# A change to a kernel

A Trainium2 kernel in raw Bass. Each change is traced through the code before it is run; then its result is given, and at the end why.

## The inputs

From the reference program:

~~~python
kernel_name = 'mk_adaln_d1_jaxref_r4_9dfe2f'
~~~

The reference program's inputs, by name, type and shape:

~~~text
L0_attn_x: float32 [4, 512, 512]
L0_attn_wq_down: float32 [512, 192]
L0_attn_wq_up: float32 [192, 2048]
L0_attn_wq_rope: float32 [192, 1024]
L0_attn_wkv_down: float32 [512, 128]
L0_attn_wk_up: float32 [128, 2048]
L0_attn_wv_up: float32 [128, 2048]
L0_attn_wk_rope: float32 [512, 64]
L0_attn_wo: float32 [2048, 512]
L0_ffn_router_w: float32 [16, 512]
L0_ffn_w_gate: float32 [16, 512, 352]
L0_ffn_w_up: float32 [16, 512, 352]
L0_ffn_w_down: float32 [16, 352, 512]
L0_ffn_sh_gate: float32 [512, 1408]
L0_ffn_sh_up: float32 [512, 1408]
L0_ffn_sh_down: float32 [1408, 512]
L0_ffn_sh_gate_w: float32 [512, 1]
L0_c: float32 [4, 512]
L0_wmod: float32 [512, 3072]
~~~

## The kernel

This version passes the check below. Parts that the changes do not touch are left out, as marked.

~~~python
from contextlib import ExitStack
import concourse.bass as bass
from concourse import mybir
F32 = mybir.dt.float32
F32R = mybir.dt.float32r
BF16 = mybir.dt.bfloat16
U32 = mybir.dt.uint32
I32 = mybir.dt.int32
ALU = mybir.AluOpType
ACT = mybir.ActivationFunctionType
AX = mybir.AxisListType
P = 128
B, L, H = 4, 512, 512
NH, HD, RD = 16, 128, 64
QR, KVR = 192, 128
E, TOPK, IM, ISH = 16, 4, 352, 1408
N = B * L
KC = H // P
TT = L // P
NT = N // P
# ... lines 21 to 25 left out
HG = 4
NG = NH // HG
# ... lines 28 to 30 left out
RW = E + 1
TS = 256
TILES = N * TOPK // TS + E
CHUNKS = TILES * TS // P
IC = [(0, 128), (128, 128), (256, 96)]
NI = len(IC)
WIDTH = [max(256, (i + 1) * P) for i in range(TT)]
def r32(ap):
    return ap.bitcast(F32)
# ... lines 40 to 43 left out
def hold(eng, sem, value, passed):
    eng.wait_ge(sem, value)
    eng.sem_inc(passed, 1)
def setup_block(nc, t, d):
    with ExitStack() as ctx:
        def sb(name, shape, dt=F32):
            return ctx.enter_context(nc.sbuf_tensor(name, shape, dt))
        def sem(name):
            return ctx.enter_context(nc.semaphore(name))
# ... lines 53 to 72 left out
        ps = ctx.enter_context(nc.psum_tensor("ps_setup", [P, 8, 512], F32))
# ... lines 74 to 80 left out
        wo_loaded = [sem(f"wo_loaded{quarter}") for quarter in range(NG)]
# ... lines 82 to 110 left out
        def load_wo(sp, quarter):
            first = quarter * HG
            sp.dma_start(wo[:, first % (2 * HG):first % (2 * HG) + HG, :],
                         d["wo"].rearrange("(h p) n -> p h n", p=HD)[:, first:first + HG, :]).then_inc(
                wo_loaded[quarter], 16)
        @block.sync
        def _(sp):
# ... lines 118 to 127 left out
            for h in range(NH):
# ... lines 129 to 131 left out
                sp.dma_start(r32(d["head_w"][h]), r32(head_w[:, h % 2, :, :].rearrange("p s c -> p (s c)"))).then_inc(
# ... lines 133 to 136 left out
            for par in range(2):
                sp.wait_ge(head_stored[par], 16 * NH // 2)
# ... lines 139 to 157 left out
        def _(act):
# ... lines 159 to 171 left out
            for dst, src, at, width in pieces:
                act.dma_start(down_raw[:, :, dst:dst + width], src[:, :, at:at + width]).then_inc(down_loaded, 16)
            act.dma_start(rw_row[0:E, :], d["router_w"]).then_inc(router_loaded, 16)
            act.dma_start(rw_row[E:RW, :], d["sh_gate_w"].rearrange("n a -> a n")).then_inc(router_loaded, 16)
            for name in ("rope_q", "rope_kc", "rope_ks"):
                act.dma_start(t[name][:, :], d[name]).then_inc(tables_loaded, 16)
            for h in range(NH):
# ... lines 179 to 182 left out
                nc.scalar.activation(head_w[:, h % 2, 2, :], ps[:, M_PS[h % 2], P:2 * P], ACT.Copy).then_inc(m_hi, 1)
                act.wait_ge(o_mm, h + 1)
                nc.scalar.activation(t["wo_hi"][:, h, :], ps[:, O_PS[h % 2], :], ACT.Copy).then_inc(o_hi, 1)
# ... lines 186 to 193 left out
        def turn(pe, h):
            if h % (NH // 2) == 0:
                pe.wait_ge(up_loaded[h // (NH // 2)], 64)
            if h >= 2:
                pe.wait_ge(turned_copied, h - 1)
            cols = slice(h * HD, (h + 1) * HD)
            bank = T_PS[h % 2]
            ident = t["ident"]
            nc.tensor.transpose(ps[:, bank, 0:P], wq_up[:, cols], ident[:, :])
            nc.tensor.transpose(ps[:, bank, P:P + QX], wq_up1[:, cols], ident[0:QX, 0:QX])
            nc.tensor.transpose(ps[:, bank, P + QX:2 * P], wq_up1[:, cols], ident[0:QX, 0:QX])
            nc.tensor.transpose(ps[:, bank, 2 * P:3 * P], wk_up[:, cols], ident[:, :])
            nc.tensor.transpose(ps[:, bank, 3 * P:4 * P], wv_up[:, cols], ident[:, :]).then_inc(turned, 1)
        @block.tensor
        def _(pe):
# ... lines 209 to 215 left out
            for h in range(NH):
# ... lines 217 to 226 left out
                if h % HG == 0:
                    pe.wait_ge(wo_loaded[h // HG], 16)
# ... lines 229 to 253 left out
        def split_products(dve, h):
            dve.wait_ge(m_hi, h + 1)
            nc.vector.tensor_tensor(head_w[:, h % 2, 1, :], ps[:, M_PS[h % 2], 0:P], r32(head_w[:, h % 2, 0, :]),
                                    ALU.subtract).then_inc(m_lo, 1)
            nc.vector.tensor_tensor(head_w[QX:P, h % 2, 2, :], ps[QX:P, M_PS[h % 2], P:2 * P],
                                    r32(head_w[QX:P, h % 2, 2, :]), ALU.subtract).then_inc(m_lo, 1)
            dve.wait_ge(rope_hi, h + 1)
            for half in range(2):
                out = slice(half * RD, (half + 1) * RD)
                nc.vector.tensor_tensor(head_w[QX:P, h % 2, 5, out], wqr1[QX:P, h * RD:(h + 1) * RD],
                                        r32(head_w[QX:P, h % 2, 5, out]), ALU.subtract).then_inc(rope1_lo, 1)
            dve.wait_ge(o_hi, h + 1)
            nc.vector.tensor_tensor(t["wo_lo"][:, h, :], ps[:, O_PS[h % 2], :], r32(t["wo_hi"][:, h, :]),
                                    ALU.subtract).then_inc(o_lo, 1)
        def take_mod(dve, j):
# ... lines 269 to 281 left out
            nc.vector.scalar_tensor_tensor(gate_abs[:, :], gate_row[:, :], -1.0, gate_row[:, :],
                                           ALU.mult, ALU.max).then_inc(gate_step, 1)
            nc.vector.tensor_scalar(gate_sgn[:, :], gate_row[:, :], 0.0, 2.0, ALU.is_ge,
                                    ALU.mult).then_inc(gate_step, 1)
# ... lines 286 to 288 left out
            nc.vector.scalar_tensor_tensor(mod_rows[:, half, :], gate_sgn[:, :], -1.0, gate_abs[:, :],
                                           ALU.add, ALU.mult).then_inc(gates_ready, 1)
        @block.vector
        def _(dve):
# ... lines 293 to 296 left out
            nc.vector.reciprocal(c_silu[:, :], c_silu[:, :]).then_inc(c_step, 1)
            dve.wait_ge(c_step, 2)
            nc.vector.tensor_tensor(c_silu[:, :], c_row[:, :], c_silu[:, :], ALU.mult).then_inc(c_step, 1)
# ... lines 300 to 305 left out
            for h in range(NH):
# ... lines 307 to 314 left out
                if h == NMOD + 1:
                    dve.wait_ge(router_mm, 1)
                    nc.vector.tensor_copy(t["router_T"][:, :, :].rearrange("p k e -> p (k e)"),
                                          ps[:, R_PS, 0:KC * RW]).then_inc(router_ready, 1)
# ... lines 319 to 322 left out
                if 2 <= h <= KC + 1:
                    dve.wait_ge(down_hi, h - 1)
                    nc.vector.tensor_tensor(t["down_lo"][:, h - 2, :], down_raw[:, h - 2, :],
                                            r32(t["down_hi"][:, h - 2, :]), ALU.subtract).then_inc(down_lo, 1)
            split_products(dve, NH - 1)
def attention_block(nc, t, d):
    with ExitStack() as ctx:
        def sb(name, shape, dt=F32):
            return ctx.enter_context(nc.sbuf_tensor(name, shape, dt))
        def sem(name):
# ... lines 333 to 347 stand in the diff
        q0_lo = sb("q0_lo", [P, L], F32R)
        q1_hi2 = sb("q1_hi2", [P, L], F32R)
        q1_lo = sb("q1_lo", [QX, L], F32R)
        kv_hi = sb("kv_hi", [P, L], F32R)
        kv_lo = sb("kv_lo", [P, L], F32R)
        kr_hi = sb("kr_hi", [P, L], F32R)
        kr_lo = sb("kr_lo", [P, L], F32R)
# ... lines 355 to 358 left out
        mod2 = r32(qc_hi[:, :, :])
        qc_lo = sb("qc_lo", [P, 2, L], F32R)
        qr_full = sb("qr_full", [P, L])
        qr_hi = sb("qr_hi", [P, 2, L], F32R)
        qr_lo = sb("qr_lo", [P, 2, L], F32R)
        mx = sb("mx", [P, 2, TT])
        nmx = sb("nmx", [P, 2, TT])
        sums = sb("sums", [P, 2, TT])
# ... lines 367 to 372 stand in the diff
        PROJ = [0, 1, 6, 7, 2]
        x_loaded = sem("x_loaded")
        ga_loaded = sem("ga_loaded")
        head_loaded = [sem(f"head_loaded{par}") for par in range(2)]
        x1_stored = sem("x1_stored")
        h2_stored = sem("h2_stored")
        mod_loaded = sem("mod_loaded")
        scaled_ready = sem("scaled_ready")
        rows_ready = sem("rows_ready")
        stats_ready = sem("stats_ready")
        mv_ready = sem("mv_ready")
# ... lines 384 to 390 stand in the diff
        h_hi_ready = sem("h_hi_ready")
        h_lo_ready = sem("h_lo_ready")
        proj_mm = sem("proj_mm")
        lat_hi = sem("lat_hi")
        lat_lo = sem("lat_lo")
        kv_full_ready = sem("kv_full_ready")
        kr_parts = sem("kr_parts")
# ... lines 398 to 400 left out
        zeros_ready = sem("zeros_ready")
        passed = {name: sem(f"passed_{name}") for name in ("sp", "pool", "dve", "act")}
        qr_mm = sem("qr_mm")
        qc_mm = sem("qc_mm")
        qr_full_ready = sem("qr_full_ready")
        qr_hi_ready = sem("qr_hi_ready")
        qr_lo_ready = sem("qr_lo_ready")
        qc_hi_ready = sem("qc_hi_ready")
        qc_lo_ready = sem("qc_lo_ready")
# ... lines 410 to 412 left out
        exp_done = sem("exp_done")
# ... lines 414 to 417 left out
        pt_lo_ready = sem("pt_lo_ready")
        ctx_mm = sem("ctx_mm")
        ctx_hi_ready = sem("ctx_hi_ready")
        ctx_lo_ready = sem("ctx_lo_ready")
        out_mm = sem("out_mm")
        gated_ready = sem("gated_ready")
# ... lines 424 to 430 stand in the diff
                for semaphore in seeded:
                    pool.sem_inc(semaphore, 1)
        def after(eng, semaphore, n):
            eng.wait_ge(semaphore, n + 1)
        block = ctx.enter_context(nc.Block())
        def steps(eng, b, step):
            step(b, 0, 0, first=True)
            with eng.Fori(0, NG - 1) as g:
# ... lines 439 to 445 stand in the diff
        def _(sp):
            def batch(b, last=False):
                hold(sp, gated_ready, 1 + b * (NG * TT), passed["sp"])
                sp.dma_start(ga_b[:, :], d["mod_rows"][bass.ds(b, 1), 0, :].to_broadcast([P, H])).then_inc(ga_loaded, 16)
                for h in range(2):
                    hold(sp, qc_mm, 1 + at_head(b, 0), passed["sp"])
                    sp.dma_start(r32(head_w[:, h, :, :].rearrange("p s c -> p (s c)")),
                                 r32(d["head_w"][h])).then_inc(head_loaded[h], 16)
                hold(sp, x1_stored, 1 + b * 16, passed["sp"])
                sp.dma_start(xt[:, :, :], d["x"][bass.ds(b, 1)].rearrange("a (t p) n -> p (a t) n", p=P)).then_inc(
                    x_loaded, 16)
                with sp.Fori(1, NH // 2) as pair:
                    for h in range(2):
                        hold(sp, qc_mm, 1 + at_head(b, pair * 2 + (h - 1)), passed["sp"])
# ... lines 460 to 469 stand in the diff
                                 ).then_inc(mod_loaded, 16)
                hold(sp, x_added, b * (NG * TT) + NG * TT, passed["sp"])
                sp.dma_start(d["x1"][bass.ds(b, 1)].rearrange("a (t p) n -> p (a t) n", p=P),
# ... lines 473 to 480 stand in the diff
            sp.dma_start(xn[:, :, :], d["x"][0].rearrange("(t p) n -> p t n", p=P)).then_inc(xn_loaded, 16)
            with sp.Fori(0, B - 1) as b:
# ... lines 483 to 504 stand in the diff
                    for tile in range(TT):
                        done = at_head(b, k) - HG + tile
# ... lines 507 to 539 stand in the diff
            def probs_high(b, k, i):
                done = at_head(b, k) * TT
                act.wait_ge(probs_T, done + (i + 1))
                if i == 0:
                    after(act, ctx_mm, at_head(b, k))
                nc.scalar.activation(pt_hi[:, 0:i + 1, i * P:(i + 1) * P],
                                     ps[:, PT, 0:(i + 1) * P].rearrange("p (k q) -> p k q", q=P),
                                     ACT.Copy).then_inc(pt_hi_ready, 1)
            def exps(b, k, par, i):
                act.wait_ge(nmx_ready, at_head(b, k) * TT + (i + 1))
# ... lines 550 to 556 stand in the diff
                    if not first:
                        probs_high(b, k - 1, i)
                    if not tail:
                        exps(b, k, j % 2, i)
                if not first:
                    after(act, ctx_mm, at_head(b, k))
# ... lines 563 to 572 stand in the diff
                act.wait_ge(v_T, b + 1)
# ... lines 574 to 592 stand in the diff
            def queries(b, k, par):
                n = at_head(b, k)
                pe.wait_ge(head_loaded[par], n * 8 + (16 - 8 * par))
                for bank, slot, mm, free in ((QRP, 3, qr_mm, qr_full_ready), (QC, 0, qc_mm, qc_lo_ready)):
# ... lines 597 to 603 left out
            def score(b, k, par, i, first):
                n = at_head(b, k)
                if i == 0:
                    after(pe, qc_lo_ready, n + 1)
                    after(pe, qr_lo_ready, n + 1)
                after(pe, exp_done, n * TT if first else n * TT + (i + 1 - TT))
# ... lines 610 to 626 left out
            def context(b, k):
# ... lines 628 to 632 left out
                for c in range(1, TT):
                    first_q = min(c, TT - 2) * P
                    three(nc, ps[:, CT, first_q:], v_hi[:, c, :], v_lo[:, c, :], pt_hi[:, c, first_q:],
                          pt_lo[:, c, first_q:], False, False)
                nc.tensor.matmul(ps[:, CT, :], v_lo[:, 0, :], pt_hi[:, 0, :], start=False,
                                 stop=True).then_inc(ctx_mm, 1)
            def project_out(b, k):
                n = at_head(b, k)
                after(pe, ctx_lo_ready, n)
                for tile in range(TT):
                    bank = PT + tile % 2
                    if tile >= 2:
                        after(pe, gated_ready, n - HG + (tile - 1))
                    for j in range(HG):
                        q = slice(tile * P, (tile + 1) * P)
                        head = bass.ds(k + (j - HG), 1) if not isinstance(k, int) else slice(k + j - HG, k + j - HG + 1)
                        w_hi, w_lo = (t[w][:, head, :].rearrange("p a n -> p (a n)") for w in ("wo_hi", "wo_lo"))
                        nc.tensor.matmul(ps[:, bank, :], ctx_hi[:, j, q], w_hi, start=(j == 0), stop=False)
                        nc.tensor.matmul(ps[:, bank, :], ctx_hi[:, j, q], w_lo, start=False, stop=False)
# ... lines 652 to 658 stand in the diff
                    if not first:
                        turn_probs(b, k - 1, (j - 1) % 2, i, after_out=(j == 1 and i == 0))
                    if not tail:
                        score(b, k, j % 2, i, first)
                if not first:
# ... lines 664 to 674 stand in the diff
                    cols = slice(m * P, (m + 1) * P)
                    for c in range(KC):
                        last = three(nc, ps[:, bank, :], t["down_hi"][:, c, cols], t["down_lo"][:, c, cols],
                                     h_hi[:, c, :], h_lo[:, c, :], c == 0, c == KC - 1)
# ... lines 679 to 742 stand in the diff
                n = at_head(b, k)
                dve.wait_ge(qr_mm, n + 1)
                after(dve, qr_lo_ready, n)
                nc.vector.tensor_tensor(qr_full[:, :], ps[:, QRP, :], t["rope_q"][:, :], ALU.mult).then_inc(
                    qr_full_ready, 1)
                after(dve, qr_full_ready, n + 1)
                nc.vector.tensor_copy(qr_hi[:, par, :], qr_full[:, :]).then_inc(qr_hi_ready, 1)
                dve.wait_ge(qc_hi_ready, n + 1)
                low(qc_lo[:, par, :], ps[:, QC, :], qc_hi[:, par, :], qc_lo_ready)
            def probs_low(b, k, i):
                dve.wait_ge(pt_hi_ready, at_head(b, k) * TT + (i + 1))
                out = (slice(None), slice(0, i + 1), slice(i * P, (i + 1) * P))
                low(pt_lo[out], ps[:, PT, 0:(i + 1) * P].rearrange("p (k q) -> p k q", q=P), pt_hi[out],
                    pt_lo_ready)
            def maxima(b, k, par, i):
                done = at_head(b, k) * TT
                dve.wait_ge(scores_mm, done + (i + 1))
                nc.vector.reduce_max(mx[:, par, i:i + 1], ps[:, S0 + i, 0:(i + 1) * P], AX.X).then_inc(mx_ready, 1)
                dve.wait_ge(mx_ready, done + (i + 1))
                nc.vector.tensor_scalar(nmx[:, par, i:i + 1], mx[:, par, i:i + 1], -SCALE, None,
                                        ALU.mult).then_inc(nmx_ready, 1)
            def normalize(b, k, par, i):
                done = at_head(b, k) * TT
                after(dve, exp_done, done + (i + 1))
                nc.vector.reciprocal(rsum[:, par, i:i + 1], sums[:, par, i:i + 1]).then_inc(rsum_ready, 1)
# ... lines 768 to 774 stand in the diff
                    if not first:
                        probs_low(b, k - 1, i)
                    if not tail:
                        maxima(b, k, j % 2, i)
                        if i > 0:
# ... lines 780 to 788 stand in the diff
                        after(dve, out_mm, done + 1)
                        if tile >= 2:
                            dve.wait_ge(x_added, done - 1)
                        nc.vector.tensor_tensor(gated[:, tile % 2, :], ps[:, PT + tile % 2, :], ga_b[:, :],
# ... lines 793 to 820 stand in the diff
                dve.wait_ge(ga_loaded, b * 16 + 16)
# ... lines 822 to 828 stand in the diff
            return outer.enter_context(nc.sbuf_tensor(name, shape, dt))
        t = {"logits": sb("logits", [P, NT, RW])}
        with ExitStack() as attn:
            def sa(name, shape, dt=F32):
                t[name] = attn.enter_context(nc.sbuf_tensor(name, shape, dt))
            sa("ident", [P, P])
            sa("eps", [P, 1])
# ... lines 836 to 838 left out
            sa("rope_kc", [P, L])
            sa("rope_ks", [P, L])
            sa("mod", [P, B, 2 * KC])
            sa("router_T", [P, KC, RW])
# ... lines 843 to 857 left out
        "before": np.tile(np.tril(np.ones((E, E), np.float32), -1).reshape(1, -1), (P, 1)),
# ... lines 859 to 869 left out
def route_block(nc, t, d):
    with ExitStack() as ctx:
        def sb(name, shape, dt=F32):
            return ctx.enter_context(nc.sbuf_tensor(name, shape, dt))
        def sem(name):
            return ctx.enter_context(nc.semaphore(name))
        expert_ids = sb("expert_ids", [P, E])
        before = sb("before", [P, E, E])
# ... lines 878 to 883 left out
        probs = sb("router_probs", [P, NT, E])
# ... lines 885 to 903 left out
        ps = ctx.enter_context(nc.psum_tensor("ps_route", [P, 2, 512], F32))
# ... lines 905 to 929 left out
        def _(act):
# ... lines 931 to 933 left out
            nc.scalar.activation(probs[:, :, :], probs[:, :, :], ACT.Exp).then_inc(exp_ready, 1)
# ... lines 935 to 942 left out
        def _(dve):
            done = [0]
            def step(ins):
                done[0] += 1
                ins.then_inc(step_done, 1)
                dve.wait_ge(step_done, done[0])
# ... lines 949 to 952 left out
            nc.vector.tensor_tensor(probs[:, :, :], logits, wide(top_logit[:, :]), ALU.subtract).then_inc(
# ... lines 954 to 976 left out
            nc.vector.tensor_tensor(member[:, :, :], member[:, :, :], chosen[:, 3, :, :], ALU.add).then_inc(
# ... lines 978 to 1012 left out
def shared_block(nc, t, d):
    with ExitStack() as ctx:
        def sb(name, shape, dt=F32):
            return ctx.enter_context(nc.sbuf_tensor(name, shape, dt))
        def sem(name):
            return ctx.enter_context(nc.semaphore(name))
        acc = t["acc"]
        h_hi = sb("h2_hi", [P, KC, N], F32R)
        h_lo = sb("h2_lo", [P, KC, N], F32R)
# ... lines 1022 to 1031 left out
        ps = ctx.enter_context(nc.psum_tensor("ps_shared", [P, 8, 512], F32))
# ... lines 1033 to 1047 left out
        def _(sp):
# ... lines 1049 to 1054 left out
            for part, name in ((h_hi, "h2_hi"), (h_lo, "h2_lo")):
                for b in range(B):
                    cols = slice(b * L, (b + 1) * L)
                    sp.dma_start(r32(part[:, :, cols]), r32(d[name][:, :, cols].rearrange("c p n -> p c n"))).then_inc(
# ... lines 1059 to 1062 left out
        def _(pool):
# ... lines 1064 to 1068 left out
            for s in range(NS):
# ... lines 1070 to 1076 left out
                nc.gpsimd.tensor_tensor(dn_lo[:, par, :, :], dn_raw[:, :, :], r32(dn_hi[:, par, :, :]),
                                        ALU.subtract).then_inc(w_lo_ready, 1)
                for tb in range(B):
                    for i, (_, rows) in enumerate(IC):
                        m = (s * B + tb) * NI + i
                        pool.wait_ge(act_hi_ready, m + 1)
                        nc.gpsimd.tensor_tensor(act_lo[0:rows, i, :], act_full[0:rows, m % 2, :],
                                                r32(act_hi[0:rows, i, :]), ALU.subtract).then_inc(act_lo_ready, 1)
# ... lines 1085 to 1088 left out
        def _(act):
            for m in range(NS * B * NI):
                i, (_, rows) = m % NI, IC[m % NI]
                act.wait_ge(up_mm, m + 1)
                nc.scalar.activation(silu[0:rows, m % 2, :], ps[0:rows, 2 * (m % 2), :], ACT.Silu).then_inc(
# ... lines 1094 to 1097 left out
                nc.scalar.activation(act_hi[0:rows, i, :], act_full[0:rows, m % 2, :], ACT.Copy).then_inc(
# ... lines 1099 to 1129 left out
        def _(dve):
            for s in range(NS):
# ... lines 1132 to 1139 left out
                for tb in range(B):
                    for i, (_, rows) in enumerate(IC):
# ... lines 1142 to 1145 left out
                        nc.vector.tensor_tensor(act_full[0:rows, m % 2, :], silu[0:rows, m % 2, :],
                                                ps[0:rows, 2 * (m % 2) + 1, :], ALU.mult).then_inc(act_full_ready, 1)
                    for i in range(TT):
                        tile = tb * TT + i
                        done = s * B * TT + tile
                        dve.wait_ge(down_mm, done + 1)
                        weight = t["shared_weight"][:, tile:tile + 1]
                        if s == 0:
                            nc.vector.tensor_scalar(acc[:, tile, :], ps[:, Y + i, :], weight, None,
                                                    ALU.mult).then_inc(y_added, 1)
                        else:
                            dve.wait_ge(y_added, done - B * TT + 1)
                            nc.vector.scalar_tensor_tensor(acc[:, tile, :], ps[:, Y + i, :], weight, acc[:, tile, :],
                                                           ALU.mult, ALU.add).then_inc(y_added, 1)
def routed_block(nc, t, d):
    with ExitStack() as ctx:
        def sb(name, shape, dt=F32):
            return ctx.enter_context(nc.sbuf_tensor(name, shape, dt))
        def sem(name):
            return ctx.enter_context(nc.semaphore(name))
# ... lines 1166 to 1171 left out
        h_hi = sb("h_tile_hi", [P, KC, TS], F32R)
        h_lo = sb("h_tile_lo", [P, KC, TS], F32R)
# ... lines 1174 to 1184 left out
        ps = ctx.enter_context(nc.psum_tensor("ps_routed", [P, 8, 512], F32))
# ... lines 1186 to 1197 left out
        h_hi_ready = sem("h_tile_hi_ready")
        h_lo_ready = sem("h_tile_lo_ready")
# ... lines 1200 to 1206 left out
        passed = {name: sem(f"passed2_{name}") for name in ("sp", "pool")}
        seeded = (gu_lo_ready, dn_lo_ready, turned, h_lo_ready, act_full_ready, act_lo_ready, down_mm,
                  y_ready, *y_stored)
        with nc.Block() as seeds:
            @seeds.gpsimd
            def _(pool):
                for semaphore in seeded:
                    pool.sem_inc(semaphore, 2)
        def after(eng, semaphore, n):
            eng.wait_ge(semaphore, n + 2)
        block = ctx.enter_context(nc.Block())
        def tiles(eng, body):
# ... lines 1219 to 1240 left out
        def _(pool):
            def gather(j, par):
# ... lines 1243 to 1248 left out
                for s in range(S):
                    nc.gpsimd.indirect_dma_start(
                        rows_in[:, par, s, :], None, d["h2_rows"],
                        bass.IndirectOffsetOnAxis(ap=index[:, par, 2 * s:2 * s + 1], axis=0)).then_inc(gathered[par], 16)
            def gu_low(j, par, c):
                pool.wait_ge(gu_hi_ready, j * KC + (c + 1))
                ins = nc.gpsimd.tensor_tensor(gu_lo[:, par, c, :], gu_raw[:, par, c, :], r32(gu_hi[:, par, c, :]),
# ... lines 1256 to 1258 left out
            def act_low(j, i):
                rows = IC[i][1]
# ... lines 1261 to 1311 left out
        def _(pe):
            def turn(j, par):
                pe.wait_ge(gathered[par], of_parity(j, par, 16 * S))
                after(pe, h_lo_ready, (j - 1) * 2 + 2)
                for c in range(KC):
                    for s in range(S):
                        at = (c % 2) * TS + s * P
                        last = nc.tensor.transpose(ps[:, T + c // 2, at:at + P],
                                                   rows_in[:, par, s, c * P:(c + 1) * P], ident[:, :])
                last.then_inc(turned, 1)
# ... lines 1322 to 1347 left out
        def _(dve):
# ... lines 1349 to 1357 left out
            def h_low(j):
                for half in range(2):
                    dve.wait_ge(h_hi_ready, j * 2 + (half + 1))
                    out = (slice(None), slice(2 * half, 2 * half + 2))
                    nc.vector.tensor_tensor(h_lo[out].rearrange("p c n -> p (c n)"), ps[:, T + half, :],
                                            r32(h_hi[out].rearrange("p c n -> p (c n)")),
                                            ALU.subtract).then_inc(h_lo_ready, 1)
            def activate(j, i):
                rows = IC[i][1]
# ... lines 1367 to 1394 left out
def combine_block(nc, t, d):
    with ExitStack() as ctx:
        def sb(name, shape, dt=F32):
            return ctx.enter_context(nc.sbuf_tensor(name, shape, dt))
        def sem(name):
            return ctx.enter_context(nc.semaphore(name))
# ... lines 1401 to 1410 left out
        def tokens(ap, b):
# ... lines 1412 to 1449 left out
        def sb(name, shape, dt=F32):
            t[name] = ctx.enter_context(nc.sbuf_tensor(name, shape, dt))
# ... lines 1452 to 1477 left out
def expert_layout(inputs):
    import numpy as np
    part = {k: np.asarray(inputs[f"L0_ffn_{k}"]) for k in ("w_gate", "w_up", "w_down", "sh_gate", "sh_up", "sh_down")}
# ... lines 1481 to 1503 left out
~~~

## The check

Each version is built for the chip and then run in the instruction-level simulator with its race detector on. The run must end, and the outputs must be finite and agree with the reference within bounds. A version can fail by a data race, a semaphore race, a deadlock, NaN or inf, wrong values, a read of memory that it has not written, or a refusal by the build. The simulator fills memory that was never written with NaN and refuses most reads of bytes that still belong to an earlier tile.

## Change 1, to the kernel above

~~~diff
--- before.py
+++ after.py
@@ -333,15 +333,16 @@
             return ctx.enter_context(nc.semaphore(name))
         xt = sb("xt", [P, TT, H])
         probs = sb("probs", [P, 2, TT, L])
-        normed, full = probs[:, 1, :, :], probs[:, 0, :, :]
+        full1 = rows = probs[:, 1, :, :]
+        full2 = probs[:, 0, :, :]
         xn = sb("xn", [P, TT, H])
         ctx_hi = sb("ctx_hi", [P, HG, L], F32R)
         ctx_lo = sb("ctx_lo", [P, HG, L], F32R)
-        h_hi, h_lo = ctx_hi, ctx_lo
+        h2_hi, h2_lo = ctx_hi, ctx_lo
         stats = sb("stats", [P, TT, 6])
-        mv = sb("mv", [P, TT, 2])
-        std = sb("std", [P, TT])
-        rstd = sb("rstd", [P, TT])
+        mv = sb("mv", [P, 2, TT, 2])
+        std = sb("std", [P, 2, TT])
+        rstd = sb("rstd", [P, 2, TT])
         mod_b = sb("mod_b", [P, 2 * KC])
         ga_b = sb("ga_b", [P, H])
         q0_hi = sb("q0_hi", [P, L], F32R)
@@ -367,6 +368,7 @@
         rsum = sb("rsum", [P, 2, TT])
         pt_hi = sb("pt_hi", [P, TT, L], F32R)
         pt_lo = sb("pt_lo", [P, TT, L], F32R)
+        h_hi, h_lo = pt_hi, pt_lo
         gated = sb("gated", [P, 2, H])
         ps = ctx.enter_context(nc.psum_tensor("ps_attn", [P, 8, 512], F32))
         QC, QRP, S0, PT, CT = 0, 1, 2, 6, 7
@@ -384,7 +386,8 @@
         xn_loaded = sem("xn_loaded")
         std_ready = sem("std_ready")
         rstd_ready = sem("rstd_ready")
-        normed_ready = sem("normed_ready")
+        xn_ready = sem("xn_ready")
+        rows_stored = sem("rows_stored")
         normed_T = sem("normed_T")
         mod_ready = sem("mod_ready")
         full_ready = sem("full_ready")
@@ -424,7 +427,7 @@
         x_added = sem("x_added")
         logits_mm = sem("logits_mm")
         logits_ready = sem("logits_ready")
-        seeded = (x1_stored, gated_ready, qc_mm, h2_stored, qr_full_ready, qc_lo_ready, exp_done, pt_lo_ready, ctx_lo_ready, logits_ready, logits_mm, h_lo_ready, qr_lo_ready, ctx_mm, out_mm)
+        seeded = (x1_stored, gated_ready, qc_mm, h2_stored, rows_stored, qr_full_ready, qc_lo_ready, exp_done, pt_lo_ready, ctx_lo_ready, logits_ready, logits_mm, h_lo_ready, qr_lo_ready, ctx_mm, out_mm)
         with nc.Block() as seeds:
             @seeds.gpsimd
             def _(pool):
@@ -439,7 +442,7 @@
                 for j in range(1, HG + 1):
                     step(b, g * HG + j, j)
             for j in range(1, HG + 1):
-                step(b, (NG - 1) * HG + j, j, last=(j >= HG - 1), tail=(j == HG))
+                step(b, (NG - 1) * HG + j, j, last=(j >= HG - 1), tail=(j == HG), ending=True)
         def at_head(b, k):
             return b * NH + k
         @block.sync
@@ -460,10 +463,9 @@
                         sp.dma_start(r32(head_w[:, h, :, :].rearrange("p s c -> p (s c)")),
                                      r32(d["head_w"][bass.ds(pair * 2 + h, 1)].rearrange("a p s -> (a p) s"))
                                      ).then_inc(head_loaded[h], 16)
-                if not last:
-                    hold(sp, normed_T, b * (2 * KC) + KC, passed["sp"])
-                    sp.dma_start(xn[:, :, :], d["x"][bass.ds(b + 1, 1)].rearrange("a (t p) n -> p (a t) n", p=P)
-                                 ).then_inc(xn_loaded, 16)
+                hold(sp, normed_T, b * (2 * KC) + KC, passed["sp"])
+                sp.dma_start(xn[:, :, :], d["x"][bass.ds(0 if last else b + 1, 1)].rearrange(
+                    "a (t p) n -> p (a t) n", p=P)).then_inc(xn_loaded, 16)
                 hold(sp, scores_mm, b * (NH * TT) + NH * TT, passed["sp"])
                 for row in range(2):
                     sp.dma_start(mod2[:, row, :], d["mod_rows"][bass.ds(b, 1), 2 + row, :].to_broadcast([P, H])
@@ -473,8 +475,8 @@
                              xt[:, :, :]).then_inc(x1_stored, 16)
                 hold(sp, rows_ready, b * TT + TT, passed["sp"])
                 sp.dma_start(d["h2_rows"][bass.ds(b * L, L)].rearrange("(t p) n -> p t n", p=P),
-                             normed[:, :, :]).then_inc(h2_stored, 16)
-                for part, ready, name in ((h_hi, h_hi_ready, "h2_hi"), (h_lo, h_lo_ready, "h2_lo")):
+                             rows).then_inc(rows_stored, 16)
+                for part, ready, name in ((h2_hi, h_hi_ready, "h2_hi"), (h2_lo, h_lo_ready, "h2_lo")):
                     hold(sp, ready, (ready is h_lo_ready) + b * (2 * KC) + 2 * KC, passed["sp"])
                     sp.dma_start(r32(d[name][:, :, bass.ds(b * L, L)].rearrange("c p n -> p c n")),
                                  r32(part[:, :, :])).then_inc(h2_stored, 16)
@@ -483,22 +485,26 @@
                 batch(b)
             batch(B - 1, last=True)
             after(sp, x1_stored, 16 * B)
-            after(sp, h2_stored, 48 * B)
+            after(sp, rows_stored, 16 * B)
+            after(sp, h2_stored, 32 * B)
         @block.gpsimd
         def _(pool):
-            nc.gpsimd.memset(r32(pt_hi[:, TT - 1, (TT - 2) * P:(TT - 1) * P]), 0.0).then_inc(zeros_ready, 1)
-            nc.gpsimd.memset(r32(pt_lo[:, TT - 1, (TT - 2) * P:(TT - 1) * P]), 0.0).then_inc(zeros_ready, 1)
-            def h_lows(r):
+            def normalize_xn(done):
+                hold(pool, rstd_ready, done, passed["pool"])
+                for i in range(TT):
+                    nc.gpsimd.tensor_scalar(xn[:, i, :], xn[:, i, :], mv[:, 0, i, 0:1], rstd[:, 0, i:i + 1],
+                                            ALU.subtract, ALU.mult).then_inc(xn_ready, 1)
+            def h_lows(r, lo, full, hi):
                 for c in range(1, KC, 2):
                     pool.wait_ge(h_hi_ready, r * KC + (c + 1))
-                    nc.gpsimd.tensor_tensor(h_lo[:, c, :], full[:, c, :], r32(h_hi[:, c, :]),
+                    nc.gpsimd.tensor_tensor(lo[:, c, :], full[:, c, :], r32(hi[:, c, :]),
                                             ALU.subtract).then_inc(h_lo_ready, 1)
             def rope_low(b, k, par):
                 n = at_head(b, k)
                 pool.wait_ge(qr_hi_ready, n + 1)
                 nc.gpsimd.tensor_tensor(qr_lo[:, par, :], qr_full[:, :], r32(qr_hi[:, par, :]),
                                         ALU.subtract).then_inc(qr_lo_ready, 1)
-            def step(b, k, j, first=False, last=False, tail=False):
+            def step(b, k, j, first=False, last=False, tail=False, ending=False):
                 if not last:
                     rope_low(b, k + 1, (j + 1) % 2)
                 if j == HG and not tail:
@@ -507,33 +513,31 @@
                         after(pool, gated_ready, done + 1)
                         nc.gpsimd.tensor_tensor(xt[:, tile, :], xt[:, tile, :], gated[:, tile % 2, :],
                                                 ALU.add).then_inc(x_added, 1)
+            normalize_xn(1)
             with pool.Fori(0, B) as b:
-                after(pool, h2_stored, b * 48)
-                h_lows(b * 2)
+                h_lows(b * 2, h_lo, full1, h_hi)
                 pool.wait_ge(kr_parts, b * 2 + 2)
-                nc.gpsimd.tensor_tensor(full[:, 3, :], full[:, 1, :], full[:, 2, :], ALU.add).then_inc(
+                nc.gpsimd.tensor_tensor(full1[:, 3, :], full1[:, 1, :], full1[:, 2, :], ALU.add).then_inc(
                     kr_full_ready, 1)
                 pool.wait_ge(lat_hi, b * 5 + 5)
-                nc.gpsimd.tensor_tensor(kr_lo[:, :], full[:, 3, :], r32(kr_hi[:, :]), ALU.subtract).then_inc(
+                nc.gpsimd.tensor_tensor(kr_lo[:, :], full1[:, 3, :], r32(kr_hi[:, :]), ALU.subtract).then_inc(
                     kr_lo_ready, 1)
+                for part in (pt_hi, pt_lo):
+                    nc.gpsimd.memset(r32(part[:, TT - 1, (TT - 2) * P:(TT - 1) * P]), 0.0).then_inc(zeros_ready, 1)
                 rope_low(b, 0, 0)
                 steps(pool, b, step)
-                for i in range(TT):
-                    pool.wait_ge(scaled_ready, b * TT + (i + 1))
-                    nc.gpsimd.tensor_tensor(normed[:, i, :], normed[:, i, :], mod2[:, 0, :], ALU.add).then_inc(
-                        rows_ready, 1)
-                h_lows(b * 2 + 1)
+                normalize_xn(b * (1 + TT) + 2)
+                h_lows(b * 2 + 1, h2_lo, full2, h2_hi)
         @block.scalar
         def _(act):
-            def deviations(r):
-                for i in range(TT):
-                    act.wait_ge(mv_ready, r * TT + (i + 1))
-                    nc.scalar.activation(std[:, i:i + 1], mv[:, i, 1:2], ACT.Sqrt, bias=t["eps"][:, :]).then_inc(
-                        std_ready, 1)
-            def h_highs(r):
+            def deviation(norm, tiles, done):
+                act.wait_ge(mv_ready, done)
+                nc.scalar.activation(std[:, norm, tiles], mv[:, norm, tiles, 1], ACT.Sqrt, bias=t["eps"][:, :]
+                                     ).then_inc(std_ready, 1)
+            def h_highs(r, hi, full):
                 for c in range(KC):
                     act.wait_ge(full_ready, r * KC + (c + 1))
-                    nc.scalar.activation(h_hi[:, c, :], full[:, c, :], ACT.Copy).then_inc(h_hi_ready, 1)
+                    nc.scalar.activation(hi[:, c, :], full[:, c, :], ACT.Copy).then_inc(h_hi_ready, 1)
             def query_high(b, k, par):
                 after(act, qc_mm, at_head(b, k) + 1)
                 nc.scalar.activation(qc_hi[:, par, :], ps[:, QC, :], ACT.Copy).then_inc(qc_hi_ready, 1)
@@ -550,7 +554,7 @@
                 nc.scalar.activation(probs[:, par, i, 0:(i + 1) * P], ps[:, S0 + i, 0:(i + 1) * P], ACT.Exp,
                                      bias=nmx[:, par, i:i + 1], scale=SCALE,
                                      accum_out=sums[:, par, i:i + 1]).then_inc(exp_done, 1)
-            def step(b, k, j, first=False, last=False, tail=False):
+            def step(b, k, j, first=False, last=False, tail=False, ending=False):
                 for i in range(TT):
                     if i == TT - 1 and not last:
                         query_high(b, k + 1, (j + 1) % 2)
@@ -563,10 +567,9 @@
                     if j == 1:
                         after(act, out_mm, at_head(b, k) - 1)
                     nc.scalar.activation(ctx_hi[:, j - 1, :], ps[:, CT, :], ACT.Copy).then_inc(ctx_hi_ready, 1)
+            deviation(0, slice(0, TT), TT)
             with act.Fori(0, B) as b:
-                deviations(b * 2)
-                after(act, h2_stored, b * 48)
-                h_highs(b * 2)
+                h_highs(b * 2, h_hi, full1)
                 for m, (out, bank) in enumerate(((q0_hi[:, :], 0), (q1_hi2[:, :], 1), (kv_hi[:, :], 6))):
                     act.wait_ge(proj_mm, b * 5 + (m + 1))
                     nc.scalar.activation(out, ps[:, bank, :], ACT.Copy).then_inc(lat_hi, 1)
@@ -574,19 +577,22 @@
                 nc.scalar.activation(v_hi[:, :, :].rearrange("p t c -> p (t c)"), ps[:, 3, :], ACT.Copy).then_inc(
                     lat_hi, 1)
                 act.wait_ge(kr_full_ready, b + 1)
-                nc.scalar.activation(kr_hi[:, :], full[:, 3, :], ACT.Copy).then_inc(lat_hi, 1)
+                nc.scalar.activation(kr_hi[:, :], full1[:, 3, :], ACT.Copy).then_inc(lat_hi, 1)
                 query_high(b, 0, 0)
+                after(act, h2_stored, b * 32)
                 steps(act, b, step)
-                deviations(b * 2 + 1)
-                h_highs(b * 2 + 1)
+                deviation(0, slice(0, TT), b * (2 * TT) + 2 * TT)
+                for i in range(TT):
+                    deviation(1, slice(i, i + 1), b * (2 * TT) + 2 * TT + (i + 1))
+                h_highs(b * 2 + 1, h2_hi, full2)
                 hold(act, logits_mm, 1 + b + 1, passed["act"])
                 nc.scalar.activation(t["logits"][:, bass.ds(b * TT, TT), :].rearrange("p t e -> p (t e)"),
                                      ps[:, PT, 0:TT * RW], ACT.Copy).then_inc(logits_ready, 1)
         @block.tensor
         def _(pe):
-            def turn(rows, i):
+            def turn(tokens, i):
                 for c in range(KC):
-                    ins = nc.tensor.transpose(ps[:, S0 + c, i * P:(i + 1) * P], rows[:, i, c * P:(c + 1) * P],
+                    ins = nc.tensor.transpose(ps[:, S0 + c, i * P:(i + 1) * P], tokens[:, i, c * P:(c + 1) * P],
                                               t["ident"][:, :])
                     if i == TT - 1:
                         ins.then_inc(normed_T, 1)
@@ -652,7 +658,7 @@
                         last = nc.tensor.matmul(ps[:, bank, :], ctx_lo[:, j, q], w_hi, start=False,
                                                 stop=(j == HG - 1))
                     last.then_inc(out_mm, 1)
-            def step(b, k, j, first=False, last=False, tail=False):
+            def step(b, k, j, first=False, last=False, tail=False, ending=False):
                 for i in range(TT):
                     if i == TT - 1 and not last:
                         queries(b, k + 1, (j + 1) % 2)
@@ -664,11 +670,10 @@
                     context(b, k - 1)
                 if j == HG:
                     project_out(b, k)
-            pe.wait_ge(zeros_ready, 2)
+            for i in range(TT):
+                pe.wait_ge(xn_ready, i + 1)
+                turn(xn, i)
             with pe.Fori(0, B) as b:
-                for i in range(TT):
-                    pe.wait_ge(normed_ready, b * (2 * TT) + (i + 1))
-                    turn(xn, i)
                 after(pe, h_lo_ready, b * (2 * KC) + KC)
                 after(pe, logits_ready, b)
                 for m, bank in enumerate(PROJ):
@@ -679,64 +684,77 @@
                     last.then_inc(proj_mm, 1)
                 pe.wait_ge(kv_full_ready, b + 1)
                 for i in range(TT):
-                    last = nc.tensor.transpose(ps[:, 3, i * P:(i + 1) * P], full[:, 0, i * P:(i + 1) * P],
+                    last = nc.tensor.transpose(ps[:, 3, i * P:(i + 1) * P], full1[:, 0, i * P:(i + 1) * P],
                                                t["ident"][:, :])
                 last.then_inc(v_T, 1)
                 pe.wait_ge(lat_lo, b * 4 + 2)
                 queries(b, 0, 0)
                 pe.wait_ge(lat_lo, b * 4 + 4)
                 pe.wait_ge(kr_lo_ready, b + 1)
+                pe.wait_ge(zeros_ready, b * 2 + 2)
                 steps(pe, b, step)
                 for i in range(TT):
                     pe.wait_ge(rows_ready, b * TT + (i + 1))
-                    turn(normed, i)
+                    turn(rows, i)
                 pe.wait_ge(full_ready, b * (2 * KC) + 2 * KC)
+                for i in range(TT):
+                    pe.wait_ge(xn_ready, b * TT + (TT + i + 1))
+                    turn(xn, i)
                 after(pe, gated_ready, b * (NG * TT) + NG * TT)
                 for i in range(TT):
                     for c in range(KC):
-                        last = nc.tensor.matmul(ps[:, PT, i * RW:(i + 1) * RW], full[:, c, i * P:(i + 1) * P],
+                        last = nc.tensor.matmul(ps[:, PT, i * RW:(i + 1) * RW], full2[:, c, i * P:(i + 1) * P],
                                                 t["router_T"][:, c, :], start=(c == 0), stop=(c == KC - 1))
                 last.then_inc(logits_mm, 1)
         @block.vector
         def _(dve):
-            def statistics(src, n, i):
+            def statistics(src, norm, i, n):
                 nc.vector.bn_stats(stats[:, i, :], src[:, i, :]).then_inc(stats_ready, 1)
                 hold(dve, stats_ready, n + (i + 1), passed["dve"])
-                nc.vector.bn_aggr(mv[:, i, :], stats[:, i, :]).then_inc(mv_ready, 1)
-            def normalize_rows(out, src, n, i):
-                dve.wait_ge(std_ready, n + (i + 1))
-                nc.vector.reciprocal(rstd[:, i:i + 1], std[:, i:i + 1]).then_inc(rstd_ready, 1)
-                dve.wait_ge(rstd_ready, n + (i + 1))
-                nc.vector.tensor_scalar(out[:, i, :], src[:, i, :], mv[:, i, 0:1], rstd[:, i:i + 1],
-                                        ALU.subtract, ALU.mult).then_inc(normed_ready, 1)
-            def h_low(r, c):
+                nc.vector.bn_aggr(mv[:, norm, i, :], stats[:, i, :]).then_inc(mv_ready, 1)
+            def inverse(norm, tiles, done):
+                dve.wait_ge(std_ready, done)
+                nc.vector.reciprocal(rstd[:, norm, tiles], std[:, norm, tiles]).then_inc(rstd_ready, 1)
+            def h_low(r, c, lo, full, hi):
                 dve.wait_ge(h_hi_ready, r * KC + (c + 1))
-                nc.vector.tensor_tensor(h_lo[:, c, :], full[:, c, :], r32(h_hi[:, c, :]), ALU.subtract).then_inc(
+                nc.vector.tensor_tensor(lo[:, c, :], full[:, c, :], r32(hi[:, c, :]), ALU.subtract).then_inc(
                     h_lo_ready, 1)
-            def take_turned(r, second):
-                after(dve, h_lo_ready, r * KC)
+            def take_first(b):
                 for c in range(KC):
-                    dve.wait_ge(normed_T, r * KC + (c + 1))
-                    if second:
-                        nc.vector.tensor_copy(full[:, c, :], ps[:, S0 + c, :]).then_inc(full_ready, 1)
-                    else:
-                        nc.vector.tensor_scalar(full[:, c, :], ps[:, S0 + c, :], mod_b[:, KC + c:KC + c + 1],
-                                                mod_b[:, c:c + 1], ALU.mult, ALU.add).then_inc(full_ready, 1)
+                    dve.wait_ge(normed_T, b * (2 * KC) + (c + 1))
+                    nc.vector.tensor_scalar(full1[:, c, :], ps[:, S0 + c, :], mod_b[:, KC + c:KC + c + 1],
+                                            mod_b[:, c:c + 1], ALU.mult, ALU.add).then_inc(full_ready, 1)
+                    if c == 1:
+                        after(dve, h_lo_ready, b * (2 * KC))
                     if c % 2 == 1:
-                        h_low(r, c - 1)
+                        h_low(b * 2, c - 1, h_lo, full1, h_hi)
+            def take_second(b):
+                for c in range(KC):
+                    dve.wait_ge(normed_T, b * (2 * KC) + (KC + c + 1))
+                    nc.vector.tensor_copy(full2[:, c, :], ps[:, S0 + c, :]).then_inc(full_ready, 1)
+                    if c == 1:
+                        after(dve, h_lo_ready, b * (2 * KC) + KC)
+                    if c % 2 == 1:
+                        h_low(b * 2 + 1, c - 1, h2_lo, full2, h2_hi)
             def finish_rows(b, tile):
-                n, done = (b * 2 + 1) * TT, (b * NH + NH) - HG + tile
+                at = b * (2 * TT) + 2 * TT
+                done = (b * NH + NH) - HG + tile
                 after(dve, gated_ready, done + 1)
                 nc.vector.tensor_tensor(xt[:, tile, :], xt[:, tile, :], gated[:, tile % 2, :], ALU.add).then_inc(
                     x_added, 1)
                 dve.wait_ge(x_added, done + 1)
-                statistics(xt, n, tile)
-                normalize_rows(normed, xt, n, tile)
+                statistics(xt, 1, tile, at)
+                dve.wait_ge(mv_ready, at + (tile + 1))
                 if tile == 0:
                     dve.wait_ge(mod_loaded, b * 32 + 32)
-                dve.wait_ge(normed_ready, n + (tile + 1))
-                nc.vector.tensor_tensor(normed[:, tile, :], normed[:, tile, :], mod2[:, 1, :], ALU.mult).then_inc(
-                    scaled_ready, 1)
+                nc.vector.scalar_tensor_tensor(rows[:, tile, :], xt[:, tile, :], mv[:, 1, tile, 0:1], mod2[:, 1, :],
+                                               ALU.subtract, ALU.mult).then_inc(scaled_ready, 1)
+                done = b * (1 + TT) + (2 + tile + 1)
+                inverse(1, slice(tile, tile + 1), done)
+                dve.wait_ge(rstd_ready, done)
+                dve.wait_ge(scaled_ready, b * TT + (tile + 1))
+                nc.vector.scalar_tensor_tensor(rows[:, tile, :], rows[:, tile, :], rstd[:, 1, tile:tile + 1],
+                                               mod2[:, 0, :], ALU.mult, ALU.add).then_inc(rows_ready, 1)
             def low(out, bank, hi, ready):
                 nc.vector.tensor_tensor(out, bank, r32(hi), ALU.subtract).then_inc(ready, 1)
             def query_rope(b, k, par):
@@ -768,7 +786,7 @@
                 dve.wait_ge(rsum_ready, done + (i + 1))
                 nc.vector.tensor_scalar(probs[:, par, i, 0:(i + 1) * P], probs[:, par, i, 0:(i + 1) * P],
                                         rsum[:, par, i:i + 1], None, ALU.mult).then_inc(probs_ready, 1)
-            def step(b, k, j, first=False, last=False, tail=False):
+            def step(b, k, j, first=False, last=False, tail=False, ending=False):
                 for i in range(TT):
                     if i == TT - 1 and not last:
                         query_rope(b, k + 1, (j + 1) % 2)
@@ -780,9 +798,16 @@
                             normalize(b, k, j % 2, i - 1)
                 if not tail:
                     normalize(b, k, j % 2, TT - 1)
+                if ending and not tail and j >= HG - 2:
+                    if j == HG - 2:
+                        dve.wait_ge(xn_loaded, b * 16 + 32)
+                    for i in range((j - HG + 2) * TT // 2, (j - HG + 3) * TT // 2):
+                        statistics(xn, 0, i, b * (2 * TT) + TT)
                 if not first:
                     dve.wait_ge(ctx_hi_ready, at_head(b, k))
                     low(ctx_lo[:, j - 1, :], ps[:, CT, :], ctx_hi[:, j - 1, :], ctx_lo_ready)
+                if tail:
+                    inverse(0, slice(0, TT), b * (1 + TT) + 2)
                 if j == HG:
                     for tile in range(TT):
                         done = at_head(b, k) - HG + tile
@@ -793,28 +818,26 @@
                                                 ALU.mult).then_inc(gated_ready, 1)
                         if tail:
                             finish_rows(b, tile)
+            dve.wait_ge(xn_loaded, 16)
+            for i in range(TT):
+                statistics(xn, 0, i, 0)
+            inverse(0, slice(0, TT), 1)
             with dve.Fori(0, B) as b:
                 nc.vector.tensor_copy(mod_b[:, :], t["mod"][:, bass.ds(b, 1), :].rearrange("p a k -> p (a k)")
                                       ).then_inc(mod_ready, 1)
                 dve.wait_ge(mod_ready, b + 1)
-                dve.wait_ge(xn_loaded, b * 16 + 16)
-                for i in range(TT):
-                    statistics(xn, b * (2 * TT), i)
-                for i in range(TT):
-                    normalize_rows(xn, xn, b * (2 * TT), i)
-                after(dve, logits_mm, b)
-                after(dve, h2_stored, b * 48)
-                take_turned(b * 2, False)
+                after(dve, rows_stored, b * 16)
+                take_first(b)
                 dve.wait_ge(lat_hi, b * 5 + 1)
                 low(q0_lo[:, :], ps[:, 0, :], q0_hi[:, :], lat_lo)
                 dve.wait_ge(lat_hi, b * 5 + 2)
                 low(q1_lo[:, :], ps[0:QX, 1, :], q1_hi2[0:QX, :], lat_lo)
                 dve.wait_ge(lat_hi, b * 5 + 3)
-                nc.vector.tensor_copy(full[:, 0, :], ps[:, 6, :]).then_inc(kv_full_ready, 1)
+                nc.vector.tensor_copy(full1[:, 0, :], ps[:, 6, :]).then_inc(kv_full_ready, 1)
                 low(kv_lo[:, :], ps[:, 6, :], kv_hi[:, :], lat_lo)
                 dve.wait_ge(proj_mm, b * 5 + 5)
-                nc.vector.tensor_tensor(full[:, 1, :], ps[:, 7, :], t["rope_kc"][:, :], ALU.mult).then_inc(kr_parts, 1)
-                nc.vector.tensor_tensor(full[:, 2, :], ps[:, 2, :], t["rope_ks"][:, :], ALU.mult).then_inc(kr_parts, 1)
+                nc.vector.tensor_tensor(full1[:, 1, :], ps[:, 7, :], t["rope_kc"][:, :], ALU.mult).then_inc(kr_parts, 1)
+                nc.vector.tensor_tensor(full1[:, 2, :], ps[:, 2, :], t["rope_ks"][:, :], ALU.mult).then_inc(kr_parts, 1)
                 dve.wait_ge(lat_hi, b * 5 + 4)
                 low(v_lo[:, :, :].rearrange("p t c -> p (t c)"), ps[:, 3, :], v_hi[:, :, :].rearrange("p t c -> p (t c)"),
                     lat_lo)
@@ -822,7 +845,7 @@
                 dve.wait_ge(x_loaded, b * 16 + 16)
                 query_rope(b, 0, 0)
                 steps(dve, b, step)
-                take_turned(b * 2 + 1, True)
+                take_second(b)
 def block_kernel(nc, d):
     with ExitStack() as outer:
         def sb(name, shape, dt=F32):
~~~

### Trace

1. The hunks, in order.
 - Buffers: `normed`/`full` become `full1 = rows = probs[:,1]` and `full2 = probs[:,0]`. `ctx_hi/ctx_lo` are now only `h2_hi/h2_lo`. `mv`, `std`, `rstd` gain a dim of 2. `h_hi, h_lo = pt_hi, pt_lo`.
 - Semaphores: `normed_ready` goes; `xn_ready` and the seeded `rows_stored` come. `steps` passes `ending=True`.
 - SP: the xn load runs in every batch; the rows store counts on `rows_stored`, so `h2_stored` gets 32 per batch.
 - Pool: `normalize_xn` is added, the zero memsets move inside the loop, and the shift add leaves.
 - ACT: `deviation`; the `h2_stored` wait moves to just before `steps`.
 - PE: `turn(xn)` runs before the loop and near each batch end; the `zeros_ready` wait is per batch.
 - DVE: `statistics`, `inverse`, `take_first`, `take_second`, a fused `finish_rows`, and xn statistics in steps j=2 and j=3.

2. Counts of the norm chain. `mv_ready` and `stats_ready` are 4 before the loop and gain 8 per batch. Batch 0: xn statistics use n=4 and reach 8; `deviation(0)` waits `b*8+8` = 8; `finish_rows` has at=8 and waits 9..12. Batch 3: base 28, xn to 32, rows to 36; the waits are 32 and 33..36. `std_ready` and `rstd_ready` are 1 at the start and gain 5: batch 0 waits 2, then 3..6; batch 3 waits 17, then 18..21. `done = b*(1+TT)+(2+tile+1)` agrees. The ending ranges are j=2 → 0,1 and j=3 → 2,3, all four tiles. The counts agree.

3. Can the tail deadlock? DVE at j=4 does its `probs_low`, waits `ctx_hi_ready`, issues `ctx_lo`, then `inverse(0)` waits for ACT's `deviation(0)`. ACT reaches that after its own tail step, whose last item is the `ctx_hi` copy; that copy needs `ctx_mm` and nothing after `inverse`. ACT then takes `deviation(1, i)` one at a time as DVE produces `mv_ready`, and DVE consumes them in that order. No cycle.

4. Can the xn load starve DVE? SP's last head hold is `1 + at_head(b,14)`, met by the query products of heads 0 to 13, and head 13's are issued in step k=12. Then `normed_T >= b*8+4`: the pre-loop turn gives 4, `turn(rows)` 8, `turn(xn)` 12 = (b+1)*8+4. So it is already true. DVE waits `xn_loaded >= b*16+32` at k=14: the initial 16 plus this load. Batch 3 loads x[0], reaching 80, and waits 80. The useless last normalization works on finite data and its turned result is never taken.

5. Is xn overwritten while in use? The DMA follows `normed_T` at b*8+4, the end of PE's reads, and PE followed `xn_ready`, the end of Pool's in-place writes; Pool followed `rstd_ready`, after DVE's statistics. `xn_ready` counts 4, then waits `b*4+4+i+1` = 5..8 in batch 0 and 17..20 in batch 3. `mv[:,0]` is rewritten at k=14, after Pool's earlier read reached DVE through PE's `normed_T`. `tensor_scalar` on Pool touches SBUF alone, with fp32 [P,1] scalars. Closed.

6. PSUM. `turn(xn)` writes banks 2..5 after `full_ready >= b*8+8`, so all four `take_second` copies have read them. While DVE reads 2..5 in the next `take_first`, each bank after its own `normed_T` count, PE writes logits to bank 6; the projection, which reuses bank 2, waits `h_lo_ready` at b*8+4 plus the seed, after every take. The Trainium skill's PSUM page makes collisions a matter of bank and quadrant; these banks differ. Closed.

7. `full1` and `full2`. `take_first(b+1)` overwrites rows: readers are the rows DMA (`after(dve, rows_stored, b*16)`) and `turn(rows)`, covered by `normed_T`. DVE no longer waits `logits_mm`; the router product reads `full2`. The next writer of `probs[:,0]` is ACT's head 0 exp, and ACT itself held `logits_mm >= b+2`. Pool's reads of `full2` for `h2_lo` precede that exp: PE's projection needs the new lows total, which includes all the old ones. Head 1's exp into `full1` follows `kr_lo_ready`, PE, scores and `nmx_ready`. Closed.

8. `h_hi`/`h_lo` on `pt_hi`/`pt_lo`. ACT's new `h_highs` follows ACT's wait on `ctx_mm` of head 15, the last context reading pt. DVE and Pool write `pt_lo` after `h_hi_ready`, so they inherit that. The memset of block (3, 256:384) sits after `kr_parts >= 2b+2`, and DVE gives those after `proj_mm` b*5+5, so the last projection has read h. PE waits `zeros_ready >= 2b+2` before heads. The causal writes cover c <= i, so that block stays zero for the batch, and the context with c=3 reads 256:512. Later probs writes are behind PE's transposes. Closed.

9. The DMA of `h2_hi/h2_lo` may still run as the next batch begins. The writers of `ctx_hi` are ACT copies, behind `after(act, h2_stored, b*32)`; `ctx_lo` is written by DVE after `ctx_hi_ready`. Each batch gives exactly 32, and the next pair is not yet issued at that wait. SP does not depend on ACT's steps before issuing this pair. Closed.

10. `h_lo_ready` is counted by both Pool and DVE. SP's hold for 8b+9 was formerly ordered before new increments by the `h2_stored` waits; now Pool's c=1 of batch b+1 may come before SP looks. Could that stand in for DVE's last of batch b? Batch 0 needs seed 1, Pool 4, DVE 4. Pool's fifth follows ACT's c=1, which follows DVE's c=1 take, behind DVE's fourth low. The vector queue is strict FIFO by the PSUM page, and DVE's `mod_ready` wait on an instruction issued after that low stands between them. The added Pool increment therefore cannot replace a missing one. The DVE wait at c=1 needs 8b+1 with its own 4b: Pool must have its old 4b, and a newer one implies them. `take_second` with 8b+5 is alike. Semantically sound, though the least tightly ordered count in the change.

11. Values and operands. The new rows are ((x-mean)*mod2[1])*rstd + mod2[0], algebraically the old order. The first op waits `mv_ready` and `mod_loaded`, the second `scaled_ready` and `rstd_ready`. mod2 lies in `qc_hi`; the next query copy follows `qc_mm`, and PE had waited `rows_ready`. `mv[:, norm, tiles, 1]` and `std[:, norm, tiles]` have equal shapes, [P,4] or [P,1]. Growth is 64 bytes per partition and one semaphore net.

12. The counters match, aliases have closing waits, and no cycle appears. The riskiest new access is the projection operand in `pt_hi/pt_lo`, closed by ACT's `ctx_mm` wait and by `kr_parts` before the memset; the loosest wait is SP's on `h_lo_ready`, closed by DVE's queue order. The forecast is a pass.

Verdict before the run: it passes the check (chance of passing: 82 in 100).

### Result

The version passed the check.

## Why change 1 passed

A near version failed with a semaphore race:

~~~text
SemaphoreRace: DVE (I-2951) increments semaphore 161:h_lo_ready from 9 to 10 and is not ordered after SP (I-1059)'s wait for it >= 9, which can be met by Pool (I-1247) (incremented it to 7), Pool (I-1251) (incremented it to 9) and also by Pool (I-1247) (incremented it to 7) and this update: on hardware the wait may pass after either.
~~~

From that version to this one:

~~~diff
--- before.py
+++ after.py
@@ -491,5 +491,5 @@
         def _(pool):
             def normalize_xn(done):
-                pool.wait_ge(rstd_ready, done)
+                hold(pool, rstd_ready, done, passed["pool"])
                 for i in range(TT):
                     nc.gpsimd.tensor_scalar(xn[:, i, :], xn[:, i, :], mv[:, 0, i, 0:1], rstd[:, 0, i:i + 1],
@@ -725,4 +725,6 @@
                     nc.vector.tensor_scalar(full1[:, c, :], ps[:, S0 + c, :], mod_b[:, KC + c:KC + c + 1],
                                             mod_b[:, c:c + 1], ALU.mult, ALU.add).then_inc(full_ready, 1)
+                    if c == 1:
+                        after(dve, h_lo_ready, b * (2 * KC))
                     if c % 2 == 1:
                         h_low(b * 2, c - 1, h_lo, full1, h_hi)
@@ -731,4 +733,6 @@
                     dve.wait_ge(normed_T, b * (2 * KC) + (KC + c + 1))
                     nc.vector.tensor_copy(full2[:, c, :], ps[:, S0 + c, :]).then_inc(full_ready, 1)
+                    if c == 1:
+                        after(dve, h_lo_ready, b * (2 * KC) + KC)
                     if c % 2 == 1:
                         h_low(b * 2 + 1, c - 1, h2_lo, full2, h2_hi)
~~~

The tightest place is SP's wait for `h_lo_ready` >= 9 before it stores `h2_lo`. Nine is the seed 1 plus four Pool and four DVE lows of batch 0. The change took `after(dve, h2_stored, b*48)` and the wait at the head of `take_turned` away, so the vector queue may enter batch 1 while Pool still owes its last `h2_lo` slice.

The line that keeps the count exact is `after(dve, h_lo_ready, b * (2 * KC))` at c == 1 in `take_first`. At b = 1 it waits for 9, so DVE's first low of batch 1 can only come after all nine have arrived. Pool's own newer increments come behind its older ones in its program.

The near version lacks that line. Its message names the gap: SP's wait can be met by Pool's increments to 7 and to 9, or by Pool's to 7 and DVE I-2951. In the second case the store could read slice 3 before Pool has written it; that reading is not run. The twin wait in `take_second`, 8b+5, names the first norm's count, which PE has already waited for before the `normed_T` that `take_second` needs. Neither it nor the third differing line, the `hold` in `normalize_xn`, is named by the message, and no run tests either alone.

The deciding rule, from the message, is that a wait must not be satisfiable by a later increment in place of an intended one.

On a chip. No chip run of this version is shown, and a pass in the simulator leaves that open.

The trace in hindsight. The forecast was right. Step 10 decided it: it singled out `h_lo_ready` and noted "The DVE wait at c=1 needs 8b+1 with its own 4b", which is the real guard, but gave it one clause and spent its argument on a Pool increment replacing a DVE one. The message shows the other direction: a new DVE increment replacing Pool's last.

Step 12 is false in "closed by DVE's queue order". DVE's queue does not order Pool's fourth low of batch 0; the near version has the same queue order and fails. The added wait for 9 closes it.

The recounted values of steps 2, 4 and 5 hold. The result settles, for the checker, the doubt about this count.

To carry over. When a change removes loop-head waits and two engines increment one counter, check for each engine whether its next-trip increment can stand in for the other engine's last one before a third engine's wait passes.
